# A change to a kernel

A Trainium2 kernel in raw Bass. Each change is traced through the code before it is run; then its result is given, and at the end why.

## The inputs

From the reference program:

~~~python
kernel_name = 'mk_seq_postln_d1_jaxref_r8_bf76f9'
_drawn_inputs = setup_inputs
def setup_inputs(seed: int=0):
    np.random.seed(seed)
    _w = jnp.asarray
    def _L0_attn_setup():
        import jax, jax.numpy as jnp
        import numpy as np
        DIM = 128
        HEADS = 16
        HEAD_DIM = DIM // HEADS
        FEAT = 32
        B, N = (4, 512)
        def _elu1(x):
            return jnp.where(x > 0, x + 1.0, jnp.exp(x))
        key = jax.random.key(seed)
        k_x, k_qkv, k_proj, k_wo, k_bo = jax.random.split(key, 5)
        x = jax.random.normal(k_x, (B, N, DIM), dtype=jnp.float32)
        w_qkv = jax.random.normal(k_qkv, (DIM, 3 * DIM), dtype=jnp.float32) * (1.0 / np.sqrt(DIM))
        proj_matrix = jax.random.normal(k_proj, (HEADS, HEAD_DIM, FEAT), dtype=jnp.float32) * (1.0 / np.sqrt(HEAD_DIM))
        w_out = jax.random.normal(k_wo, (DIM, DIM), dtype=jnp.float32) * (1.0 / np.sqrt(DIM))
        b_out = jax.random.normal(k_bo, (DIM,), dtype=jnp.float32) * 0.01
        return {'x': x, 'w_qkv': w_qkv, 'proj_matrix': proj_matrix, 'w_out': w_out, 'b_out': b_out}
    _L0_attn_in = _L0_attn_setup()
    def _L0_ffn_setup():
        import jax, jax.numpy as jnp
        import numpy as np
        EPS = 1e-12
        def _l2norm(v):
            n = jnp.sqrt(jnp.sum(v * v, axis=-1, keepdims=True))
            return v / jnp.maximum(n, EPS)
        key = jax.random.key(seed)
        ks = jax.random.split(key, 6)
        B, S, D, F, E = (2, 256, 128, 512, 8)
        std = 0.02
        return {'x': jax.random.normal(ks[0], (B, S, D), jnp.float32), 'Wp': jax.random.normal(ks[1], (D, D), jnp.float32) * (1.0 / np.sqrt(D)), 'sim_matrix': jax.random.normal(ks[2], (E, D), jnp.float32) * std, 'temperature': jnp.asarray(1.0, jnp.float32), 'W1': jax.random.normal(ks[3], (E, D, F), jnp.float32) * (1.0 / np.sqrt(D)), 'b1': jnp.zeros((E, F), jnp.float32), 'W2': jax.random.normal(ks[4], (E, F, D), jnp.float32) * (1.0 / np.sqrt(F)), 'b2': jnp.zeros((E, D), jnp.float32)}
    _L0_ffn_in = _L0_ffn_setup()
    _d = {'L0_attn_x': _L0_attn_in['x'], 'L0_attn_w_qkv': _L0_attn_in['w_qkv'], 'L0_attn_proj_matrix': _L0_attn_in['proj_matrix'], 'L0_attn_w_out': _L0_attn_in['w_out'], 'L0_attn_b_out': _L0_attn_in['b_out'], 'L0_ffn_Wp': _L0_ffn_in['Wp'], 'L0_ffn_sim_matrix': _L0_ffn_in['sim_matrix'], 'L0_ffn_temperature': _L0_ffn_in['temperature'], 'L0_ffn_W1': _L0_ffn_in['W1'], 'L0_ffn_b1': _L0_ffn_in['b1'], 'L0_ffn_W2': _L0_ffn_in['W2'], 'L0_ffn_b2': _L0_ffn_in['b2']}
    _x0 = _d['L0_attn_x']
    _d['L0_attn_x'] = jax.random.normal(jax.random.fold_in(jax.random.key(seed), 1), (8, 512, 128), dtype=_x0.dtype)
    del _x0
    return _d
def setup_inputs(seed=0):
    import zlib
    import numpy as np
    out = dict(_drawn_inputs(seed))
    spreads = {'L0_ffn_b1': (0.0, 0.1), 'L0_ffn_b2': (0.0, 0.1)}
    factors = {}
    for name, (base, spread) in spreads.items():
        noise = np.random.default_rng([zlib.crc32(name.encode()), seed]).standard_normal(out[name].shape)
        drawn = base * np.exp(spread * noise) if base else spread * noise
        out[name] = jnp.asarray(drawn.astype(out[name].dtype))
    for name, factor in factors.items():
        out[name] = (out[name] * factor).astype(out[name].dtype)
    return out
~~~

## The kernel

This version passes the check below. Parts that the changes do not touch are left out, as marked.

~~~python
from contextlib import ExitStack
import concourse.bass as bass
from concourse import mybir
F32 = mybir.dt.float32
F32R = mybir.dt.float32r
BF16 = mybir.dt.bfloat16
U32 = mybir.dt.uint32
I32 = mybir.dt.int32
ALU = mybir.AluOpType
ACT = mybir.ActivationFunctionType
AX = mybir.AxisListType
def build_layer(nc, x, w_qkv, proj_matrix, w_out, b_out, wp, sim, temperature, w1, b1, w2, b2, out, comb_dram):
    SEQS, N, D = x.shape
    HEADS, HD, FEAT = proj_matrix.shape
    E, _, F = w1.shape
    P = 128
    T = N // P
    NF = HEADS * FEAT
    FC = NF // P
    HC = HEADS // FC
    VW = HD + 1
    KC = HC * VW
    CH = F // P
    GW = D + E
# ... lines 25 to 31 left out
    EARLY = 4
    N1 = -(-(2 * N * EARLY - E * (P - 1)) // P)
    N2 = NT - N1
    SEGS = SEQS * E
    BIG = 1.0e9
    MAGIC = 12582912.0
    HALF_UP = 127.0 / 128 - 63.5 / 128
    HALF_DOWN = -63.5 / 128
    CW = F + CH
    BW = CW + D
    XR = 16
    YR = 12
    LOOK = 4
    WR = 3
    XB = 4
# ... lines 47 to 56 stand in the diff
    C_AT = {0: 47, 1: 51, 2: 55, 3: 59, 4: 63, 5: 67, 6: 71}
    C_AGGR, C_SHIFT, C_ROWS, C_STORE = 6, 9, 10, 13
    with ExitStack() as ctx:
        def sb(name, shape, dt=F32):
            return ctx.enter_context(nc.sbuf_tensor(name, shape, dt))
        def sem(name):
            return ctx.enter_context(nc.semaphore(name))
        xs_dram = nc.dram_tensor("routed_rows", (E * CAP, XW), F32, kind="Internal").ap()
        y_dram = nc.dram_tensor("expert_rows", (PAIRS, D), F32, kind="Internal").ap()
        ident = sb("ident", [P, P])
        tri, ones_b = sb("tri", [P, P], BF16), sb("ones_b", [P, P], BF16)
        iota8 = sb("iota8", [P, T, 2, E])
        iota_i = sb("iota_i", [P, T, 2, E], I32)
        head_mask = sb("head_mask", [P, HEADS])
        kv_mask = sb("kv_mask", [P, HC])
# ... lines 72 to 94 left out
        gate_w = sb("gate_w", [P, GW])
# ... lines 96 to 106 left out
        q_feat = sb("q_feat", [P, FC, N])
        kv_t = sb("kv_t", [P, 2, HC, FEAT])
        kv_bd = sb("kv_bd", [P, FC, HC, VW])
# ... lines 110 to 112 left out
        attnT = sb("attnT", [P, N])
# ... lines 114 to 118 left out
        x2T = sb("x2T", [P, N])
# ... lines 120 to 127 left out
        member = sb("member", [P, T + 1, E], BF16)
        pos0 = sb("pos0", [P, SEQS + 1, E])
        pos = sb("pos", [P, T, E])
# ... lines 131 to 167 left out
        pair = [ctx.enter_context(nc.psum_tensor(f"pair{i}", [P, 2, N], F32)) for i in range(2)]
        B = [pair[0][:, 0, :], pair[0][:, 1, :], pair[1][:, 0, :], pair[1][:, 1, :]]
        B += [ctx.enter_context(nc.psum_tensor(f"bank{i}", [P, N], F32))[:, :] for i in range(4, 8)]
        s_in_qkv, s_in_wo, s_in_gate, s_in_bias, s_in_w2 = (
            sem("s_in_" + n) for n in ("qkv", "wo", "gate", "bias", "w2"))
        s_in_w1 = sem("s_in_w1")
        s_const = sem("s_const")
        s_dest = sem("s_dest")
# ... lines 176 to 181 left out
        s_gfold, s_gw = sem("s_gfold"), sem("s_gw")
        s_x_in = [sem(f"s_x_in{i}") for i in range(XB)]
        s_xT, s_xT_sb, s_xT_hi, s_xT_lo = sem("s_xT"), sem("s_xT_sb"), sem("s_xT_hi"), sem("s_xT_lo")
        s_v, s_v_sb = sem("s_v"), sem("s_v_sb")
# ... lines 186 to 190 left out
        s_x2T, s_x2T_sb = sem("s_x2T"), sem("s_x2T_sb")
        s_gate, s_sq, s_nc, s_in_norm = sem("s_gate"), sem("s_sq"), sem("s_nc"), sem("s_in_norm")
        s_scores, s_best, s_gap, s_tanh = sem("s_scores"), sem("s_best"), sem("s_gap"), sem("s_tanh")
        s_route, s_member, s_rank = sem("s_route"), sem("s_member"), sem("s_rank")
        s_pos, s_slots = sem("s_pos"), sem("s_slots")
        s_sc0, s_sc1, s_bump = sem("s_sc0"), sem("s_sc1"), sem("s_bump")
        s_list1, s_tab1 = sem("s_list1"), sem("s_tab1")
        s_list2, s_tab2, s_pad_row = sem("s_list2"), sem("s_tab2"), sem("s_pad_row")
        s_pads = sem("s_pads")
        s_xt = [sem(f"s_xt{i}") for i in range(XR)]
        s_tT, s_tT_sb = sem("s_tT"), sem("s_tT_sb")
        s_up, s_w1_t, s_gelu = sem("s_up"), sem("s_w1_t"), sem("s_gelu")
        s_down, s_y = sem("s_down"), sem("s_y")
        s_ysc = [sem(f"s_ysc{i}") for i in range(YR)]
        s_yb = [sem("s_yb0"), sem("s_yb1")]
        s_yb_last = [sem(f"s_yb_last{t}") for t in range(T)]
        s_z0, s_z, s_st2 = sem("s_z0"), sem("s_z"), sem("s_st2")
        s_ln2, s_rs2, s_nm2, s_norm = sem("s_ln2"), sem("s_rs2"), sem("s_nm2"), sem("s_norm")
        s_out = [sem(f"s_out{i}") for i in range(ZR)]
        x_view = x.rearrange("s (p t) d -> s p t d", t=T)
        out_view = out.rearrange("s (p t) d -> s p t d", t=T)
# ... lines 212 to 219 stand in the diff
        def listed(i):
            return (tab1, i) if i < N1 else (tab2, i - N1)
        def wait_listed(eng, i):
            if i == 0:
                eng.wait_ge(s_tab1, 1)
            if i == N1:
                eng.wait_ge(s_tab2, 1)
        block = ctx.enter_context(nc.Block())
        @block.sync
        def _(sp):
            def load_x(s):
                wait_if(sp, s_ln1, 4 * (s - XB) + 1)
                sp.dma_start(x_tok[:, s % XB, :, :], x_view[s]).then_inc(s_x_in[s % XB], 16)
            def load_tile(i):
# ... lines 234 to 307 left out
        def _(pool):
# ... lines 309 to 370 left out
            nc.gpsimd.memset(tri[:, :], 1.0).then_inc(s_dest, 1)
            nc.gpsimd.memset(ones_b[:, :], 1.0).then_inc(s_dest, 1)
            nc.gpsimd.memset(member[:, T, :], 0.0).then_inc(s_dest, 1)
# ... lines 374 to 384 left out
            nc.gpsimd.affine_select(out=tri[:, :], in_=tri[:, :], compare_op=ALU.is_gt, fill=0.0, base=0,
                                    pattern=[[1, P]], channel_multiplier=-1).then_inc(s_dest, 1)
            nc.gpsimd.tensor_copy(part_f[:, :], part_i[:, :]).then_inc(s_dest, 1)
            nc.gpsimd.tensor_copy(pos0[:, 0, :], e_cap[:, :]).then_inc(s_dest, 1)
# ... lines 389 to 428 left out
        def _(pe):
# ... lines 430 to 433 left out
            def transpose_x(s):
                pe.wait_ge(s_x_in[s % XB], 16 * (s // XB) + 16)
                for t in range(T):
                    mm = nc.tensor.transpose(B[4][:, cols(t)], x_tok[:, s % XB, t, :], ident[:, :])
                mm.then_inc(s_xT, 1)
            def values(s):
                pe.wait_ge(s_xT_sb, s + 1)
                for t in range(T):
                    mm = nc.tensor.matmul(B[4][:, cols(t)], xT[:, s % 2, cols(t)], wqkv_raw[:, 2 * D:3 * D],
                                          start=True, stop=True)
                mm.then_inc(s_v, 1)
            def keys(s, i, j):
# ... lines 446 to 449 left out
                t = cols(2 * i + j)
                mm = three(pair[1 - i][:, j, :], xT_hi[:, s % 2, t], xT_lo[:, s % 2, t], wk_hi[:, :], wk_lo[:, :])
                if j == 1:
                    mm.then_inc(s_pre, 1)
            def queries(s, i, j):
                if j == 0:
                    pe.wait_ge(s_relu, 4 * s + i + 1)
                c = cols(2 * i + j)
                mm = three(pair[1 - i][:, j, :], wq_hi[:, c], wq_lo[:, c], xT_hi[:, s % 2, :], xT_lo[:, s % 2, :])
                if j == 1:
                    mm.then_inc(s_pre, 1)
            def sum_keys_values(s, i):
                if i == 0:
                    pe.wait_ge(s_feat, 4 * s + 2)
                    pe.wait_ge(s_v_sb, s + 1)
                at = slice(i * P, i * P + P)
                for t in range(T):
                    for c in range(FC):
                        rows = slice(c * HC * HD, (c + 1) * HC * HD)
                        w = v_sb[:, t, rows] if i == 0 else ones_f[:, :]
                        mm = nc.tensor.matmul(B[5][rows, at], w, k_feat[:, t, cols(c)], start=(t == 0),
                                              stop=(t == T - 1), tile_position=(0, c * HC * HD))
                if i == 1:
                    mm.then_inc(s_kv, 1)
            def transpose_sums(s):
                pe.wait_ge(s_kv_t, s + 1)
                pe.wait_ge(s_relu, 4 * s + 3)
                for i in range(2):
                    mm = nc.tensor.transpose(B[3][:, cols(i)], kv_t[:, i, :, :].rearrange("p h f -> p (h f)"),
                                             ident[:, :])
                mm.then_inc(s_kv_ps, 1)
            def numerators(s, t):
# ... lines 482 to 492 stand in the diff
            def transpose_attn(s):
                pe.wait_ge(s_attn, 2 * s + 2)
                for t in range(T):
                    mm = nc.tensor.transpose(B[6][:, cols(t)], attn[:, t, :, :].rearrange("p h i -> p (h i)"),
                                             ident[:, :])
                mm.then_inc(s_aT, 1)
# ... lines 499 to 508 stand in the diff
                for t in range(T):
                    mm = nc.tensor.matmul(B[7][:, cols(t)], attnT[:, cols(t)], wo[:, :], start=False, stop=(t == T - 1))
                mm.then_inc(s_mix, 1)
            def transpose_x2(s):
                pe.wait_ge(s_x2, s + 1)
                for t in range(T):
                    mm = nc.tensor.transpose(B[6][:, cols(t)], x2[:, s * T + t, 0:D], ident[:, :])
                mm.then_inc(s_x2T, 1)
            def gate(s, half):
                if half == 0:
# ... lines 519 to 526 stand in the diff
                                          start=True, stop=True)
                if half == 1:
                    mm.then_inc(s_gate, 1)
            def rank(s):
# ... lines 531 to 540 stand in the diff
            def keep_warm(n, bank):
                for _ in range(n):
                    nc.tensor.transpose(bank[:, 0:P], ident[:, :], ident[:, :])
            pe.wait_ge(s_const, 10)
            keep_warm(4, B[0])
            pe.wait_ge(s_in_qkv, 32)
            for i in range(2):
                mm = nc.tensor.transpose(B[6][:, cols(i)], wqkv_raw[:, cols(i)], ident[:, :])
            mm.then_inc(s_wqkT_ps, 1)
            transpose_x(0)
            pe.wait_ge(s_wqkT, 1)
            pe.wait_ge(s_proj_bd, 1)
            for i in (1, 0):
                nc.tensor.matmul(B[7 if i else 5], wqkT[:, i, :], proj_bd[:, :, :].rearrange("p h f -> p (h f)"),
                                 start=True, stop=True).then_inc(s_fold, 1)
# ... lines 556 to 564 left out
            nc.tensor.matmul(B[6][:, P:P + E], sim_n[:, :], ident[0:E, 0:E], start=True, stop=True)
            nc.tensor.matmul(B[6][:, P + E:P + E + E * CH], b1_rows[:, :], ident[0:E * CH, 0:E * CH],
                             start=True, stop=True).then_inc(s_cols_ps, 1)
            pe.wait_ge(s_fold_lo, 2)
            for j in range(2):
                queries(0, 0, j)
            pe.wait_ge(s_v_sb, 1)
            transpose_x(1)
            queries(0, 1, 0)
            sum_keys_values(0, 0)
            queries(0, 1, 1)
            sum_keys_values(0, 1)
            pe.wait_ge(s_cols, 1)
            nc.tensor.matmul(B[7][:, 0:E], wp_raw[:, :], simT[:, :], start=True, stop=True).then_inc(s_gfold, 1)
            for s in range(1, SEQS):
# ... lines 580 to 602 stand in the diff
                    transpose_x(s + 1)
                queries(s, 1, 0)
# ... lines 605 to 611 stand in the diff
                nc.tensor.transpose(B[2][:, 0:P], xt[:, i % XR, 0:D], ident[:, :]).then_inc(s_tT, 1)
            def up(i):
                pe.wait_ge(s_w1_t, i + 1)
                pe.wait_ge(s_tT_sb, i + 1)
                wait_if(pe, s_gelu, i - 1)
                for c in range(CH):
                    mm = nc.tensor.matmul(B[i % 2][:, cols(c)], w1_t[:, i % WR, cols(c)], xtT[:, i % 2, :],
                                          start=True, stop=True)
                mm.then_inc(s_up, 1)
            def down(i):
                wait_listed(pe, i)
                tab, j = listed(i)
                offset = pe.value_load(tab[j:j + 1, 0:1], min_val=0, max_val=(E - 1) * F)
                pe.wait_ge(s_gelu, i + 1)
                wait_if(pe, s_y, i - 1)
                if i == 0:
                    pe.wait_ge(s_in_w2, 16)
                if i == 0:
                    pe.wait_ge(s_kv_bd, SEQS)
                if i == 1:
                    pe.wait_ge(s_attn, 2 * SEQS)
                for c in range(CH):
                    rows = w2_sb[:, c * D:]
                    mm = nc.tensor.matmul(B[3 + i % 2][:, 0:D], h[:, i % 2, cols(c)], rows[:, bass.ds(offset, D)],
                                          start=(c == 0), stop=(c == CH - 1))
# ... lines 637 to 656 stand in the diff
                    gate(SEQS - 1, 0)
                    gate(SEQS - 1, 1)
                if at == "rank7":
                    rank(SEQS - 1)
                if i < NT:
                    transpose_tile(i)
                if 0 <= i - 1 < NT:
                    up(i - 1)
                if 0 <= i - 2 < NT:
                    down(i - 2)
        @block.scalar
        def _(act):
            def load_table(function):
                nc.scalar.activation(table_probe[:, :], minus_half[:, 0:1], function)
            def take_x(s):
# ... lines 672 to 676 left out
            def exps(s, i):
                act.wait_ge(s_pre, 4 * s + i + 1)
                wait_if(act, s_feat, 4 * s + i - 1)
                src = pair[1 - i % 2][:, :, :].rearrange("p j n -> p (j n)")
                nc.scalar.activation(expo[:, i % 2, :], src, ACT.Exp)
                nc.scalar.activation(relu[:, i % 2, :], src, ACT.Relu).then_inc(s_relu, 1)
            def take_sums(s):
                act.wait_ge(s_kv_ps, s + 1)
                wait_if(act, s_num, 2 * s)
                sums = B[3][:, 0:2 * P].rearrange("p (k c j i) -> p k c j i", k=2, c=FC, j=HC)
                nc.scalar.activation(kv_bd[:, :, :, 0:HD], sums[:, 0, :, :, :], ACT.Copy)
                nc.scalar.activation(kv_bd[:, :, :, HD], sums[:, 1, :, :, 0], ACT.Copy).then_inc(s_kv_bd, 1)
            def attention_T(s):
                act.wait_ge(s_aT, s + 1)
                wait_if(act, s_mix, s)
                nc.scalar.activation(attnT[:, :], B[6], ACT.Copy).then_inc(s_attnT, 1)
            def take_x2(s):
                act.wait_ge(s_x2T, s + 1)
                wait_if(act, s_gate, s)
                nc.scalar.activation(x2T[:, :], B[6], ACT.Copy).then_inc(s_x2T_sb, 1)
            def square_norms(s):
                act.wait_ge(s_gate, s + 1)
                wait_if(act, s_nc, s)
                for t in range(T):
                    at = t % 2 * GW
                    ins = nc.scalar.activation(squares[:, t, :], B[7 if t < 2 else 5][:, at:at + D], ACT.Square,
# ... lines 703 to 714 left out
            nc.scalar.activation(wk_hi[:, :], B[7], ACT.Copy).then_inc(s_fold_hi, 1)
            act.wait_ge(s_fold, 2)
            nc.scalar.activation(wq_hi[:, :], B[5], ACT.Copy).then_inc(s_fold_hi, 1)
            exps(0, 0)
            exps(0, 1)
            act.wait_ge(s_cols_ps, 1)
            nc.scalar.activation(simT[:, :], B[6][:, P:P + E], ACT.Copy).then_inc(s_cols, 1)
            nc.scalar.activation(w1_sb[:, :, F:CW], B[6][:, P + E:P + E + E * CH].rearrange("p (e c) -> p e c", e=E),
                                 ACT.Copy).then_inc(s_b1_cols, 1)
            nc.scalar.activation(gate_w[:, 0:D], B[6][:, 0:D], ACT.Copy).then_inc(s_gw, 1)
            exps(0, 2)
            take_x(1)
            exps(0, 3)
            act.wait_ge(s_gfold, 1)
# ... lines 729 to 740 stand in the diff
                attention_T(r)
                exps(s, 2)
                if s + 1 < SEQS:
# ... lines 744 to 751 stand in the diff
                for c in range(CH):
                    ins = nc.scalar.activation(h[:, i % 2, cols(c)], B[i % 2][:, cols(c)], ACT.Gelu,
                                               bias=w1_t[:, i % WR, F + c:F + c + 1])
                ins.then_inc(s_gelu, 1)
            def last_rows(s, i):
                if i == 0:
                    act.wait_ge(s_nm2, s + 1)
                for t in (2 * i, 2 * i + 1):
                    ins = nc.scalar.activation(z[:, s % ZR, t, :], z[:, s % ZR, t, :], ACT.Identity,
                                               scale=rs2[:, s % 2, t:t + 1], bias=nm2[:, s % 2, t:t + 1])
# ... lines 762 to 770 stand in the diff
                if at == "x2T":
                    take_x2(SEQS - 1)
                if at == "squares7":
                    square_norms(SEQS - 1)
                if at == "tanh7":
                    gap_to_tanh(SEQS - 1)
                if 0 <= i - 1 < NT:
                    gelu(i - 1)
                for s in range(SEQS - 1):
                    if C_ROWS <= i - C_AT[s] < C_ROWS + 2:
                        last_rows(s, i - C_AT[s] - C_ROWS)
            for i in range(2):
                act.wait_ge(s_nm2, SEQS + i)
                last_rows(SEQS - 1, i)
        @block.vector
        def _(dve):
# ... lines 787 to 791 left out
            def take_values(s):
                dve.wait_ge(s_v, s + 1)
                wait_if(dve, s_kv, s)
                nc.vector.tensor_copy(v_sb[:, :, :].rearrange("p t d -> p (t d)"), B[4]).then_inc(s_v_sb, 1)
            def features(s, i):
                dve.wait_ge(s_relu, 4 * s + i + 1)
                if i < 2:
                    wait_if(dve, s_kv, s)
                    dst = k_feat[:, 2 * i:2 * i + 2, :]
                else:
                    wait_if(dve, s_num, s)
                    dst = q_feat[:, 2 * i - 4:2 * i - 2, :]
                nc.vector.scalar_tensor_tensor(
                    out=dst.rearrange("p j n -> p (j n)"), in0=expo[:, i % 2, :], scalar=1.0, in1=relu[:, i % 2, :],
                    op0=ALU.min, op1=ALU.add).then_inc(s_feat, 1)
            def mask_key_values(s):
                dve.wait_ge(s_kv, s + 1)
                wait_if(dve, s_kv_ps, s)
                nc.vector.tensor_tensor(kv_t[:, :, :, :],
                                        B[5][:, 0:2 * P].rearrange("p (k j f) -> p k j f", k=2, j=HC),
                                        kv_mask[:, :].unsqueeze(1).unsqueeze(3).broadcast_to([P, 2, HC, FEAT]),
                                        ALU.mult).then_inc(s_kv_t, 1)
# ... lines 814 to 820 stand in the diff
                dve.wait_ge(s_den, 4 * s + 2 * i + 1)
                nc.vector.reciprocal(inv_den[:, ts, :].rearrange("p t h -> p (t h)"),
                                     den[:, ts, :].rearrange("p t h -> p (t h)")).then_inc(s_den, 1)
                dve.wait_ge(s_den, 4 * s + 2 * i + 2)
                wait_if(dve, s_aT, s)
                nc.vector.tensor_tensor(
                    attn[:, ts, :, :].rearrange("p t h i -> p (t h) i"), v[:, :, 0:HD],
                    inv_den[:, ts, :].rearrange("p t h -> p (t h)").unsqueeze(2).broadcast_to([P, G, HD]), ALU.mult)\
                    .then_inc(s_attn, 1)
            def row_statistics(rows, stats, moments, biased, semaphore, base):
                for t in range(T):
                    ins = nc.vector.bn_stats(stats[:, t, :], rows(t))
                ins.then_inc(semaphore, 1)
                dve.wait_ge(semaphore, base + 1)
# ... lines 835 to 838 left out
                nc.vector.tensor_scalar(biased[:, :], moments[:, :, 1], LN_EPS, None, ALU.add).then_inc(semaphore, 1)
            def sum_and_statistics(s):
                dve.wait_ge(s_mix, s + 1)
                nc.vector.tensor_tensor(s1[:, :, :].rearrange("p t d -> p (t d)"), B[7],
                                        x_tok[:, s % XB, :, :].rearrange("p t d -> p (t d)"), ALU.add).then_inc(s_ln1, 1)
                dve.wait_ge(s_ln1, 4 * s + 1)
                row_statistics(lambda t: s1[:, t, :], st1, mv1, ve1, s_ln1, 4 * s + 1)
# ... lines 846 to 851 left out
            def guard_norms(s):
                dve.wait_ge(s_sq, s + 1)
                nc.vector.tensor_scalar(norm_c[:, :], norm_sq[:, :], NORM_EPS ** 2, None, ALU.max).then_inc(s_nc, 1)
            def top_two(s):
                dve.wait_ge(s_in_norm, s + 1)
                for i in range(2):
                    ins = nc.vector.tensor_tensor(
                        scores[:, 2 * i:2 * i + 2, :],
                        B[7 if i == 0 else 5][:, 0:2 * GW].rearrange("p (t g) -> p t g", g=GW)[:, :, D:GW],
                        inv_norm[:, 2 * i:2 * i + 2].unsqueeze(2).broadcast_to([P, 2, E]), ALU.mult)
                ins.then_inc(s_scores, 1)
                dve.wait_ge(s_scores, s + 1)
                for t in range(T):
                    ins = nc.vector.max(best[:, t, :], scores[:, t, :])
                ins.then_inc(s_best, 1)
                dve.wait_ge(s_best, s + 1)
                nc.vector.tensor_tensor(gap[:, :], best[:, :, 0], best[:, :, 1], ALU.subtract).then_inc(s_gap, 1)
                for t in range(T):
                    ins = nc.vector.max_index(best_i[:, t, :], best[:, t, :], scores[:, t, :])
                ins.then_inc(s_route, 1)
                dve.wait_ge(s_route, 2 * s + 1)
                nc.vector.tensor_tensor(chosen[:, :, :, :], iota8[:, :, :, :],
                                        best_i[:, :, 0:2].unsqueeze(3).broadcast_to([P, T, 2, E]), ALU.is_equal)\
                    .then_inc(s_route, 1)
                dve.wait_ge(s_route, 2 * s + 2)
                nc.vector.tensor_tensor(member[:, 0:T, :], chosen[:, :, 0, :], chosen[:, :, 1, :], ALU.add)\
                    .then_inc(s_member, 1)
            def weigh(s):
                dve.wait_ge(s_tanh, s + 1)
                nc.vector.tensor_scalar(probs[:, s, :, 0], gap_tanh[:, :], 0.5, 0.5, ALU.mult, ALU.add)
                nc.vector.tensor_scalar(probs[:, s, :, 1], gap_tanh[:, :], -0.5, 0.5, ALU.mult, ALU.add)
            def place(s):
# ... lines 884 to 892 stand in the diff
                                        pos[:, :, :].unsqueeze(2).broadcast_to([P, T, 2, E]), ALU.mult)\
                    .then_inc(s_pos, 1)
                dve.wait_ge(s_pos, 4 * s + 3)
                nc.vector.tensor_reduce(pos[:, :, 0:2], pick[:, :, :, :], AX.X, ALU.add).then_inc(s_pos, 1)
                dve.wait_ge(s_pos, 4 * s + 4)
                nc.vector.tensor_copy(slot_of[:, s, :, :], pos[:, :, 0:2]).then_inc(s_slots, 1)
            def first_list():
                dve.wait_ge(s_pos, 4 * (EARLY - 1) + 2)
                nc.vector.tensor_tensor(nf_a[:, :], pos0[:, EARLY, :], e_cap[:, :], ALU.subtract).then_inc(s_list1, 1)
                dve.wait_ge(s_list1, 1)
                nc.vector.tensor_scalar(nf_b[:, :], nf_a[:, :], 1.0 / P, HALF_DOWN, ALU.mult, ALU.add)\
                    .then_inc(s_list1, 1)
                dve.wait_ge(s_list1, 2)
                nc.vector.tensor_scalar(nf_a[:, :], nf_b[:, :], MAGIC, None, ALU.add).then_inc(s_list1, 1)
# ... lines 907 to 909 left out
                nc.vector.tensor_tensor_scan(c1[:, 1:E + 1], seg_one[:, 0:E], full[:, :], 0.0, ALU.mult, ALU.add)\
# ... lines 911 to 913 left out
                nc.vector.scalar_tensor_tensor(out=base1[:, :], in0=c1[:, 0:E], scalar=-float(P), in1=e_cap[:, :],
                                               op0=ALU.mult, op1=ALU.add).then_inc(s_list1, 1)
                nc.vector.tensor_scalar(nf_b[:, :], c1[:, 0:E], -1.0, float(N1), ALU.mult, ALU.add).then_inc(s_list1, 1)
# ... lines 917 to 924 left out
                nc.vector.tensor_reduce(sum1[:, :], val1[:, :, :], AX.X, ALU.add).then_inc(s_list1, 1)
# ... lines 926 to 928 left out
                nc.vector.scalar_tensor_tensor(out=tab1[:, 2:3], in0=part_f[:, :], scalar=float(P), in1=sum1[:, 1:2],
                                               op0=ALU.mult, op1=ALU.add).then_inc(s_list1, 1)
                dve.wait_ge(s_list1, 16)
                nc.vector.tensor_copy(tab1[:, 3:4], part_f[:, :]).then_inc(s_tab1, 1)
            def second_list(part):
                if part == 0:
                    nc.vector.tensor_tensor(cnt[:, :, :], pos0[:, :, :],
                                            e_cap[:, :].unsqueeze(1).broadcast_to([P, SEQS + 1, E]), ALU.subtract)\
                        .then_inc(s_list2, 1)
                    nc.vector.tensor_copy(pad_row[:, :], pos0[:, SEQS, :]).then_inc(s_pad_row, 1)
                    dve.wait_ge(s_list2, 1)
                    nc.vector.tensor_scalar(nt_a[:, :, :], cnt[:, :, :], 1.0 / P, HALF_UP, ALU.mult, ALU.add)\
                        .then_inc(s_list2, 1)
                if part == 1:
                    dve.wait_ge(s_list2, 2)
                    nc.vector.tensor_scalar(cnt[:, :, :], nt_a[:, :, :], MAGIC, None, ALU.add).then_inc(s_list2, 1)
# ... lines 945 to 949 left out
                if part == 2:
# ... lines 951 to 954 left out
                    nc.vector.tensor_tensor_scan(c2[:, 1:SEGS + 1], seg_one[:, :], seg[:, :], 0.0, ALU.mult, ALU.add)\
# ... lines 956 to 961 left out
                if part == 4:
                    dve.wait_ge(s_list2, 8)
                    nc.vector.scalar_tensor_tensor(
                        out=base2[:, 0:SEGS].rearrange("p (s e) -> p s e", e=E),
                        in0=rel2[:, :].rearrange("p (s e) -> p s e", e=E), scalar=float(P),
                        in1=e_cap[:, :].unsqueeze(1).broadcast_to([P, SEQS, E]), op0=ALU.mult, op1=ALU.add)\
                        .then_inc(s_list2, 1)
                    nc.vector.scalar_tensor_tensor(out=base2[:, SEGS:SEGS + 1], in0=part_f[:, :], scalar=-float(P),
                                                   in1=pos0[:, SEQS, E - 1:E], op0=ALU.mult, op1=ALU.add)\
# ... lines 971 to 973 left out
                if part == 5:
# ... lines 975 to 980 left out
                    nc.vector.tensor_reduce(sum2[:, :], val2[:, :, :], AX.X, ALU.add).then_inc(s_list2, 1)
                if part == 6:
# ... lines 983 to 985 left out
                    nc.vector.scalar_tensor_tensor(out=tab2[:, 2:3], in0=part_f[:, :], scalar=float(P), in1=sum2[:, 1:2],
                                                   op0=ALU.mult, op1=ALU.add).then_inc(s_list2, 1)
# ... lines 988 to 994 left out
            nc.vector.tensor_reduce(kv_mask[:, :], head_mask[:, :].rearrange("p (c j) -> p j c", c=FC), AX.X, ALU.add)\
# ... lines 996 to 1000 left out
            nc.vector.tensor_reduce(sim_s[:, 3:4], sim_sq[:, :], AX.X, ALU.add).then_inc(s_sim, 1)
# ... lines 1002 to 1006 left out
            take_values(0)
            dve.wait_ge(s_fold_hi, 2)
            nc.vector.tensor_tensor(wq_lo[:, :], B[5], wq_hi[:, :].bitcast(F32), ALU.subtract).then_inc(s_fold_lo, 1)
            dve.wait_ge(s_sim, 4)
            dve.wait_ge(s_sim_root, 1)
            nc.vector.tensor_scalar(sim_n[:, :], sim_raw[:, :], sim_s[:, 2:3], inv_temp[:, :], ALU.mult, ALU.mult)\
                .then_inc(s_sim, 1)
            features(0, 0)
            features(0, 1)
            features(0, 2)
            x_low(1)
            features(0, 3)
            dve.wait_ge(s_kv_mask, 1)
            mask_key_values(0)
# ... lines 1021 to 1044 stand in the diff
            def take_tile(i):
                dve.wait_ge(s_tT, i + 1)
                wait_if(dve, s_up, i - 1)
                nc.vector.tensor_copy(xtT[:, i % 2, :], B[2][:, 0:P]).then_inc(s_tT_sb, 1)
            def take_w1(i):
                wait_listed(dve, i)
                tab, j = listed(i)
                shift[i] = dve.value_load(tab[j:j + 1, 1:2], min_val=0, max_val=(E - 1) * BW)
                if i == 0:
                    dve.wait_ge(s_in_w1, 16)
                    dve.wait_ge(s_b1_cols, 1)
                wait_if(dve, s_gelu, i - WR + 1)
                nc.vector.tensor_copy(w1_t[:, i % WR, :], w1_flat[:, bass.ds(shift[i], CW)]).then_inc(s_w1_t, 1)
            def take_y(i):
                dve.wait_ge(s_down, i + 1)
# ... lines 1060 to 1064 left out
                nc.vector.tensor_tensor(y_sb[:, i % YR, :], B[3 + i % 2][:, 0:D], flat[:, bass.ds(shift[i], D)], ALU.add)\
                    .then_inc(s_y, 1)
                del shift[i]
            def weigh_first(s, t):
# ... lines 1069 to 1074 left out
                nc.vector.scalar_tensor_tensor(
                    out=z[:, s % ZR, t, :], in0=yb[:, s % 2, t, 0, :], scalar=probs[:, s, t, 0:1],
                    in1=x2[:, s * T + t, 0:D], op0=ALU.mult, op1=ALU.add).then_inc(s_z0, 1)
            def weigh_second(s, t):
                dve.wait_ge(s_z0, T * s + t + 1)
                nc.vector.scalar_tensor_tensor(
                    out=z[:, s % ZR, t, :], in0=yb[:, s % 2, t, 1, :], scalar=probs[:, s, t, 1:2],
                    in1=z[:, s % ZR, t, :], op0=ALU.mult, op1=ALU.add).then_inc(s_z, 1)
# ... lines 1083 to 1085 left out
            def last_moments(s):
# ... lines 1087 to 1092 left out
                nc.vector.tensor_scalar(ve2[:, s % 2, :], mv2[:, s % 2, :, 1], LN_EPS, None, ALU.add).then_inc(s_ln2, 1)
            def shift_rows(s):
                dve.wait_ge(s_rs2, s + 1)
                nc.vector.scalar_tensor_tensor(out=nm2[:, s % 2, :], in0=mv2[:, s % 2, :, 0], scalar=-1.0, in1=rs2[:, s % 2, :],
                                               op0=ALU.mult, op1=ALU.mult).then_inc(s_nm2, 1)
            def blend(s, k):
                if 0 <= k < T:
                    weigh_first(s, k)
                if 0 <= k - 1 < T:
                    weigh_second(s, k - 1)
                if 0 <= k - 2 < T:
                    last_stats(s, k - 2)
                if k == C_AGGR:
                    last_moments(s)
                if k == C_SHIFT:
# ... lines 1108 to 1122 stand in the diff
                if at == "guard7":
                    guard_norms(SEQS - 1)
                if at == "top7":
                    top_two(SEQS - 1)
                if at == "place7":
                    place(SEQS - 1)
                if i in LIST_AT:
                    second_list(LIST_AT.index(i))
                if at == "weigh7":
                    weigh(SEQS - 1)
                if 0 <= i - 3 < NT:
                    take_y(i - 3)
                if i < NT:
                    take_tile(i)
                    take_w1(i)
                for s in range(SEQS - 1):
                    blend(s, i - C_AT[s])
            def last_half(i):
# ... lines 1141 to 1147 left out
                nc.vector.tensor_scalar(ve2[:, s % 2, ts], mv2[:, s % 2, ts, 1], LN_EPS, None, ALU.add)\
# ... lines 1149 to 1195 left out
~~~

## The check

Each version is built for the chip and then run in the instruction-level simulator with its race detector on. The run must end, and the outputs must be finite and agree with the reference within bounds. A version can fail by a data race, a semaphore race, a deadlock, NaN or inf, wrong values, a read of memory that it has not written, or a refusal by the build. The simulator fills memory that was never written with NaN and refuses most reads of bytes that still belong to an earlier tile.

## Change 1, to the kernel above

~~~diff
--- before.py
+++ after.py
@@ -47,10 +47,10 @@
     ZR = 4
     def last_tile(s):
         return min(2 * N // P * (max(s, EARLY - 1) + 1) + E - 1, NT - 1)
-    PE_TAIL = {0: "gate6_num", 1: "num", 2: "attnT", 3: "rank6_mix", 6: "x2T", 7: "gate7", 10: "rank7"}
-    ACT_TAIL = {1: "squares6", 2: "attnT", 4: "tanh6", 6: "x2T", 7: "squares7", 10: "tanh7"}
-    DVE_TAIL = {1: "guard6_heads", 2: "heads_top6", 3: "route6_stats", 5: "rows", 8: "guard7", 9: "top7", 10: "place7",
-                18: "weigh7"}
+    PE_TAIL = {0: "x2T6_num", 1: "gate6_num", 2: "attnT", 3: "mix", 4: "rank6", 6: "x2T", 7: "gate7", 10: "rank7"}
+    ACT_TAIL = {2: "squares6_attnT", 4: "tanh6", 6: "x2T", 7: "squares7", 10: "tanh7"}
+    DVE_TAIL = {1: "heads", 2: "heads_guard6", 3: "top6", 4: "stats_place6", 5: "rows", 8: "guard7", 9: "top7",
+                10: "place7", 18: "weigh7"}
     LIST_AT = (11, 12, 13, 14, 15, 16, 17)
     PADS_AT = 15
     Y_EARLY = 5
@@ -212,8 +212,7 @@
         y_view = y_dram.rearrange("(s p t k) d -> s p t k d", p=P, t=T, k=2)
         def cols(t):
             return slice(t * P, (t + 1) * P)
-        def rank_bank(s):
-            return B[7] if s < SEQS - 2 else B[5]
+        counts = B[5][:, 2 * GW:2 * GW + (T + 1) * E]
         def wait_if(eng, semaphore, value):
             if value > 0:
                 eng.wait_ge(semaphore, value)
@@ -482,11 +481,13 @@
                 if t == 0:
                     pe.wait_ge(s_feat, 4 * s + 4)
                     pe.wait_ge(s_kv_bd, s + 1)
-                if t == 2 and s + 1 < SEQS:
-                    pe.wait_ge(s_v_sb, s + 2)
+                    if s + 1 < SEQS:
+                        pe.wait_ge(s_v_sb, s + 2)
+                if t == 2:
+                    wait_if(pe, s_x2T_sb, s)
                 for c in range(FC):
                     at = (t % 2 * FC + c) * KC
-                    mm = nc.tensor.matmul(B[6 if t < 2 else 4][:, at:at + KC], q_feat[:, c, cols(t)],
+                    mm = nc.tensor.matmul(B[4 if t < 2 else 6][:, at:at + KC], q_feat[:, c, cols(t)],
                                           kv_bd[:, c, :, :], start=True, stop=True)
                 if t % 2 == 1:
                     mm.then_inc(s_num, 1)
@@ -499,10 +500,7 @@
             def mix_heads(s):
                 if s == 0:
                     pe.wait_ge(s_in_wo, 32)
-                if s < SEQS - 1:
-                    wait_if(pe, s_pos, 4 * (s - 1) + 2)
-                else:
-                    pe.wait_ge(s_scores, s)
+                wait_if(pe, s_scores, s)
                 nc.tensor.matmul(B[7], ones_row[:, :], bo[:, :].unsqueeze(1).broadcast_to([1, T, D]),
                                  start=True, stop=False)
                 pe.wait_ge(s_attnT, s + 1)
@@ -519,8 +517,6 @@
                     pe.wait_ge(s_x2T_sb, s + 1)
                 else:
                     pe.wait_ge(s_kv_t, min(s + 2, SEQS))
-                    if s == SEQS - 1:
-                        pe.wait_ge(s_pos, 4 * (s - 1) + 2)
                 for t in (2 * half, 2 * half + 1):
                     at = t % 2 * GW
                     mm = nc.tensor.matmul(B[7 if t < 2 else 5][:, at:at + GW], x2T[:, cols(t)], gate_w[:, :],
@@ -531,10 +527,10 @@
                 pe.wait_ge(s_member, s + 1)
                 pe.wait_ge(s_dest, 15)
                 W = (T + 1) * E
-                nc.tensor.matmul(rank_bank(s)[:, 0:W], tri[:, :], member[:, :, :].rearrange("p t e -> p (t e)"),
+                nc.tensor.matmul(counts, tri[:, :], member[:, :, :].rearrange("p t e -> p (t e)"),
                                  start=True, stop=False)
                 for t in range(T):
-                    mm = nc.tensor.matmul(rank_bank(s)[:, (t + 1) * E:W], ones_b[:, :],
+                    mm = nc.tensor.matmul(counts[:, (t + 1) * E:W], ones_b[:, :],
                                           member[:, t:t + 1, :].broadcast_to([P, T - t, E]),
                                           start=False, stop=(t == T - 1))
                 mm.then_inc(s_rank, 1)
@@ -580,23 +576,25 @@
                 r, q = s - 1, s - 2
                 values(s)
                 transpose_sums(r)
-                if s == 1:
-                    pe.wait_ge(s_gw, 2)
-                if q >= 0:
-                    gate(q, 0)
-                    gate(q, 1)
                 keys(s, 0, 0)
+                if q >= 0:
+                    transpose_x2(q)
                 numerators(r, 0)
                 keys(s, 0, 1)
                 numerators(r, 1)
+                if s == 1:
+                    pe.wait_ge(s_gw, 2)
+                if q >= 0:
+                    gate(q, 0)
+                    gate(q, 1)
                 keys(s, 1, 0)
                 numerators(r, 2)
                 keys(s, 1, 1)
                 numerators(r, 3)
-                if q >= 0:
-                    rank(q)
                 queries(s, 0, 0)
                 queries(s, 0, 1)
+                if q >= 0:
+                    rank(q)
                 transpose_attn(r)
                 mix_heads(r)
                 if s + 1 < SEQS:
@@ -605,7 +603,6 @@
                 sum_keys_values(s, 0)
                 queries(s, 1, 1)
                 sum_keys_values(s, 1)
-                transpose_x2(r)
             def transpose_tile(i):
                 pe.wait_ge(s_xt[i % XR], 16 * (i // XR) + 16)
                 wait_if(pe, s_tT_sb, i)
@@ -637,20 +634,22 @@
                 mm.then_inc(s_down, 1)
             for i in range(NT + 2):
                 at = PE_TAIL.get(i)
+                if at == "x2T6_num":
+                    transpose_sums(SEQS - 1)
+                    transpose_x2(SEQS - 2)
+                    numerators(SEQS - 1, 0)
+                    numerators(SEQS - 1, 1)
                 if at == "gate6_num":
-                    transpose_sums(SEQS - 1)
                     gate(SEQS - 2, 0)
                     gate(SEQS - 2, 1)
-                    numerators(SEQS - 1, 0)
-                    numerators(SEQS - 1, 1)
-                if at == "num":
                     numerators(SEQS - 1, 2)
                     numerators(SEQS - 1, 3)
                 if at == "attnT":
                     transpose_attn(SEQS - 1)
-                if at == "rank6_mix":
+                if at == "mix":
+                    mix_heads(SEQS - 1)
+                if at == "rank6":
                     rank(SEQS - 2)
-                    mix_heads(SEQS - 1)
                 if at == "x2T":
                     transpose_x2(SEQS - 1)
                 if at == "gate7":
@@ -729,12 +728,12 @@
             nc.scalar.activation(gate_w[:, D:GW], B[7][:, 0:E], ACT.Copy).then_inc(s_gw, 1)
             for s in range(1, SEQS):
                 r, q = s - 1, s - 2
+                take_sums(r)
                 if q >= 0:
                     take_x2(q)
-                take_sums(r)
+                exps(s, 0)
                 if q >= 0:
                     square_norms(q)
-                exps(s, 0)
                 exps(s, 1)
                 if q >= 0:
                     gap_to_tanh(q)
@@ -744,8 +743,8 @@
                     take_x(s + 1)
                 exps(s, 3)
             load_table(ACT.Gelu)
+            take_sums(SEQS - 1)
             take_x2(SEQS - 2)
-            take_sums(SEQS - 1)
             def gelu(i):
                 act.wait_ge(s_up, i + 1)
                 wait_if(act, s_down, i - 1)
@@ -762,9 +761,8 @@
                 ins.then_inc(s_norm, 1)
             for i in range(NT + 14):
                 at = ACT_TAIL.get(i)
-                if at == "squares6":
+                if at == "squares6_attnT":
                     square_norms(SEQS - 2)
-                if at == "attnT":
                     attention_T(SEQS - 1)
                 if at == "tanh6":
                     gap_to_tanh(SEQS - 2)
@@ -814,7 +812,7 @@
             def normalize_heads(s, i):
                 G = 2 * HEADS
                 ts = slice(2 * i, 2 * i + 2)
-                v = B[6 if i == 0 else 4][:, 0:G * VW].rearrange("p (g i) -> p g i", i=VW)
+                v = B[4 if i == 0 else 6][:, 0:G * VW].rearrange("p (g i) -> p g i", i=VW)
                 dve.wait_ge(s_num, 2 * s + i + 1)
                 nc.vector.tensor_scalar(den[:, ts, :].rearrange("p t h -> p (t h)"), v[:, :, HD], DEN_EPS, None, ALU.add)\
                     .then_inc(s_den, 1)
@@ -884,9 +882,9 @@
                 dve.wait_ge(s_rank, s + 1)
                 if s == 0:
                     dve.wait_ge(s_dest, 18)
-                nc.vector.tensor_tensor(pos[:, :, :], rank_bank(s)[:, 0:T * E].rearrange("p (t e) -> p t e", e=E),
+                nc.vector.tensor_tensor(pos[:, :, :], counts[:, 0:T * E].rearrange("p (t e) -> p t e", e=E),
                                         pos0[:, s:s + 1, :].broadcast_to([P, T, E]), ALU.add).then_inc(s_pos, 1)
-                nc.vector.tensor_tensor(pos0[:, s + 1, :], rank_bank(s)[:, T * E:(T + 1) * E], pos0[:, s, :], ALU.add)\
+                nc.vector.tensor_tensor(pos0[:, s + 1, :], counts[:, T * E:(T + 1) * E], pos0[:, s, :], ALU.add)\
                     .then_inc(s_pos, 1)
                 dve.wait_ge(s_pos, 4 * s + 2)
                 nc.vector.tensor_tensor(pick[:, :, :, :], chosen[:, :, :, :],
@@ -1021,24 +1019,25 @@
             for s in range(1, SEQS):
                 r, q = s - 1, s - 2
                 take_values(s)
-                if q >= 0:
-                    guard_norms(q)
-                    top_two(q)
                 normalize_heads(r, 0)
                 features(s, 0)
+                if q >= 0:
+                    guard_norms(q)
                 normalize_heads(r, 1)
                 if q >= 0:
+                    top_two(q)
+                features(s, 1)
+                sum_and_statistics(r)
+                if q >= 0:
                     place(q)
-                features(s, 1)
-                if q >= 0:
-                    weigh(q)
-                sum_and_statistics(r)
                 features(s, 2)
                 if s + 1 < SEQS:
                     x_low(s + 1)
+                if q >= 0:
+                    weigh(q)
+                mask_key_values(s)
                 norm_rows(r)
                 features(s, 3)
-                mask_key_values(s)
                 if q == EARLY - 1:
                     first_list()
             shift = {}
@@ -1108,15 +1107,16 @@
                     shift_rows(s)
             for i in range(NT + 14):
                 at = DVE_TAIL.get(i)
-                if at == "guard6_heads":
+                if at == "heads":
+                    normalize_heads(SEQS - 1, 0)
+                if at == "heads_guard6":
                     guard_norms(SEQS - 2)
-                    normalize_heads(SEQS - 1, 0)
-                if at == "heads_top6":
                     normalize_heads(SEQS - 1, 1)
+                if at == "top6":
                     top_two(SEQS - 2)
-                if at == "route6_stats":
+                if at == "stats_place6":
+                    sum_and_statistics(SEQS - 1)
                     place(SEQS - 2)
-                    sum_and_statistics(SEQS - 1)
                 if at == "rows":
                     norm_rows(SEQS - 1)
                     weigh(SEQS - 2)
~~~

### Trace

1. The diff, hunk by hunk.
- Tail tables: the positions of sequence 6 and 7 work move in `PE_TAIL`, `ACT_TAIL`, `DVE_TAIL`.
- `rank_bank` becomes `counts = B[5][:, 2*GW:2*GW+(T+1)*E]`. With T=4, E=8, GW=136 that is columns 272:312 of bank 5.
- `numerators`: t<2 goes to B[4], t>=2 to B[6]. The `s_v_sb` wait moves to t==0, and t==2 gains `s_x2T_sb >= s`.
- `mix_heads`: its waits become `s_scores >= s`.
- `gate`: loses the `s_pos` wait for the last sequence.
- `rank`: targets `counts`.
- PE loop: `transpose_x2(q)`, `gate(q)` and `rank(q)` move; `transpose_x2(r)` leaves the end.
- PE tail: regrouped.
- ACT loop and tail: `take_sums` before `take_x2`, `square_norms` after `exps(s,0)`, squares6 at i=2.
- DVE: `normalize_heads` banks swap and `place` reads `counts`. In the loop `place(q)` falls after `features(s,1)` and `sum_and_statistics(r)`, and `mask_key_values(s)` before `norm_rows(r)`. The tail is regrouped.

2. Bank 4. `values(s)` writes it and `take_values(s)` reads it, raising `s_v_sb` to s+1. `numerators(r,0)` now waits `s_v_sb >= r+2 = s+1` before writing. `normalize_heads(r,0)` reads it. The next writer, `transpose_x(s+1)`, follows `transpose_attn(r)`, which waits `s_attn >= 2r+2`. For r=7 the wait is skipped, but `sum_keys_values(7,0)` already waited `s_v_sb >= 8`. `down(1)` waits `s_attn >= 16`. Bank 4 closes.

3. Bank 6. At s=2, `transpose_x2(0)` overwrites the transposed attention of sequence 0. `mix_heads(0)` waited `s_attnT >= 1`, so ACT has read it. `numerators(1,2)` waits `s_x2T_sb >= 1`, given by `take_x2(0)`. At r=7 the value is 7, from `take_x2(6)`. At s=1 no x2T exists (value 0), and the setup read for `gate_w` is covered by `s_gw >= 2`, which still precedes `numerators(0,2)`. Closed.

4. Bank 7. `gate(q,0)` follows `transpose_x2(q)`, which waits `s_x2 >= q+1`; `sum_and_statistics(q)` has therefore read the mix. `mix_heads(r)` waits `s_scores >= r = q+1`, so the score reads are over. ACT's square reads precede `guard_norms(q)` and so `top_two(q)`. With counts gone from this bank, the dropped `s_pos` wait has nothing left to protect here.

5. Bank 5, gates and counts. `gate(q,1)` waits `s_kv_t >= q+2 = s`, set by `mask_key_values(r)` in DVE iteration r. That call follows `place(q-1)` in the new order, and DVE is a strict FIFO whose `place` chain waits on its own `s_pos`. `rank(q)` waits `s_member >= q+1`, after `top_two(q)`, so no gate reader remains. For `gate(7,1)`, the chain `s_x2 >= 8` from `norm_rows(7)` at DVE i=5 follows `place(6)` at i=4. These orders hold. Columns 272:312 lie inside the 512-column bank and outside 0:272.

6. Bank 5, counts against the next sums. What does `sum_keys_values(s,0)` wait for after `rank(q)`? Take s=2, q=0, r=1. PE issues `rank(0)`, `transpose_attn(1)` (`s_attn >= 4`), `mix_heads(1)` (`s_scores >= 1`, `s_attnT >= 2`), `transpose_x(3)` (`s_x_in`), `queries(2,1,0)` (`s_relu >= 10`), then `sum_keys_values(2,0)`:
`pe.wait_ge(s_feat, 4 * s + 2)` = 10 and `s_v_sb >= 3`.
The tenth `s_feat` is `features(2,1)`.
DVE now runs `top_two(0)`, `features(2,1)`, `sum_and_statistics(1)`, `place(0)`. The reads of `counts` in `place(0)` come after the increment that releases PE. Previously `place(q)` stood before `features(s,1)`, which gave the order.

7. Could another wait supply it? `s_attnT` comes from ACT `attention_T(r)`, which follows `gap_to_tanh(q)` and so needs `s_gap` of `top_two(q)`, but no `s_pos` of q. `s_x_in` for sequence s+1 needs `s_ln1` of sequence s-3. `queries(s,1,1)` has no wait. No wait by PE before either sum requires `s_pos` of q. `place(q)` waits only for `s_rank` and never for `s_kv`. So neither side is held.

8. Are the two in fact near in time? Once `s_mix` rises, DVE runs a 512-column add from PSUM, four `bn_stats`, aggregation and the add of LN_EPS, then `place(q)`. PE runs four transposes and the `queries(s,1,0)` products, then 16 matmuls into `B[5][rows, at]`, then more queries and 16 more. The two spans are of similar length, and overlap is likely in at least one of s=2..7.

9. Does this corrupt bytes? The sums take columns 0:256 and the counts 272:312. `start=True` clears written-bits, not data, and the rank group is finished. The values survive by address. The Trainium skill's PSUM page, however, states that a TensorE write and a VectorE read in one bank and quadrant collide even on disjoint columns, and that ordering must be by bank and quadrant. The sums with `tile_position=(0, c*HC*HD)` cover all four quadrants (c=0..3 at rows 0, 32, 64, 96), and `place` reads all 128 partitions. This is an unordered bank conflict, for q=0..5.

10. Other DVE buffers. `top_two(q+1)` rewrites `member`, `chosen` and `gap` after `place(q)` waited `s_rank` and its own `s_pos` and `weigh(q)` waited `s_tanh`, both in the earlier iteration. `first_list` at q=3 follows `place(3)`. `norm_sq` is guarded by `s_nc`. These close.

11. Deadlock. `mask_key_values(s)` needs `s_kv` from the sums, which need only `s_feat` 4s+2, already given. `numerators(r,2)` needs `take_x2(q)`, which ACT runs after `take_sums(r)`; PE issues its transpose before. ACT `square_norms(q)` needs `gate(q,1)`, which precedes the second keys on PE. Tail: PE i=1 numerators feed DVE i=2; ACT i=2 squares feed `guard_norms(6)`; `normalize_heads(7,1)` feeds `transpose_attn(7)` at PE i=2, then `attention_T(7)`. At i=3, `mix_heads(7)` waits for `top_two(6)`, which stands first in DVE i=3. At i=4, `rank(6)` feeds `place(6)`. No cycle appears. The Pool stream's lines are left out.

12. Weighing. Bytes, values and progress all hold in the printed lines. The one open fault is bank 5: `place(q)` reads `counts` with nothing holding back `sum_keys_values(s,·)`, because it slipped behind `features(s,1)`. It is first possible at s=2. The remaining doubt is whether the check counts disjoint columns in one bank as a conflict; it names bank conflicts as races, so the forecast is a race.

Verdict before the run: it fails with a data race (chance of passing: 30 in 100).

### Result

The version failed with a data race.

~~~text
PsumBankConflict: PSUM bank conflict (core 0): DVE READ(bank5) and the earlier PE WRITE(bank5) both use PSUM bank 5, partitions 0-31, and nothing orders them: the earlier instruction is PE instruction #266 and engine DVE is only synchronized with PE instructions through #239.
Prior Instruction I-2322 :  PE Matmult out=[dt.float32@bank5_set+128:[[512, 32], [1, 128]]] in=[dt.float32@k_feat_set:[[2048, 128], [1, 128]], dt.float32@ones_f_set:[[32, 128], [1, 32]]] start_tensor_calc=True stop_tensor_calc=False tile_size=(128, 32) tile_position=(0, 0) 
Current Instruction I-7311 : DVE TensorTensor wait:S[s_dest]>=18 out=[dt.float32@pos_set:[[32, 128], [1, 32]]] in=[dt.float32@bank5_set+272:[[512, 128], [1, 32]], dt.float32@pos0_set:[[72, 128], [0, 4], [1, 8]]] op=AluOpType.add  update:S[s_pos]++1
~~~

## Trying a fix

Step 6 of the trace found this fault. The DVE read at bank5+272 with `s_dest` >= 18 is `place(0)`; the PE write at bank5+128 with `ones_f` is `sum_keys_values(2, 1)`, PE #266, beyond #239. The sums need a wait for both `counts` reads, `s_pos` >= 4q+2; this keeps the new DVE order.

~~~diff
--- before.py
+++ after.py
@@ -462,4 +462,6 @@
                     pe.wait_ge(s_feat, 4 * s + 2)
                     pe.wait_ge(s_v_sb, s + 1)
+                    if s >= 2:
+                        pe.wait_ge(s_pos, 4 * (s - 2) + 2)
                 at = slice(i * P, i * P + P)
                 for t in range(T):
~~~

`place(s - 2)` raises `s_pos` to 4(s-2)+2 with its second read of `counts`, so both sums of s = 2 to 7 follow the reads. It needs only `rank(s - 2)` and `mix_heads(s - 1)`, which PE issues before the sums, so no cycle forms. Later `s_pos` increments follow the counted ones on DVE. The tail's `place(6)` precedes `norm_rows(7)`, which releases `gate(7, 1)`. What remains is a second fault in left-out lines that the first one hid. Chance of passing: 88 in 100.

The patched version passed the check.

The run confirms that the wait orders both `counts` reads before the sums; the patched version was not run on a chip. It cures the fault and keeps the change's order, giving up the overlap of `sum_and_statistics(s - 1)` and of the `counts` reads of `place(s - 2)` with `sum_keys_values(s, 0)` and what PE issues after it. The forecast's "It needs only" is false: `place(0)` also has `dve.wait_ge(s_dest, 18)`. Some of the lines that raise `s_dest` are left out, so on that wait the absence of a cycle rests on the run, which ended. `place(q)` ahead of `features(s, 1)` would also order them.

## Why change 1 failed

Rule, from the Trainium skill's PSUM page: a PE write and a DVE read in one bank and quadrant must be ordered, even on disjoint columns. Before the change `rank_bank` gave B[7] for sequences 0 to 5, and `mix_heads` waited on `s_pos` before it wrote there. On a chip an overlap would give an error status and mostly wrong data for the colliding reader (not run).

The trace in hindsight. The forecast was right, by the right cause; steps 6, 7 and 9 decided it. Six slips. Step 6, "Previously `place(q)` stood before `features(s,1)`, which gave the order": for q=0..5 the counts were in B[7], guarded by the `s_pos` wait in `mix_heads`. Step 7, "waits only for `s_rank`": `place(0)` also waits `s_dest` 18, and `place` waits on its own `s_pos`; neither orders the sums. Step 12, "Bytes, values and progress all hold": the PSUM page says colliding reads mostly return wrong data, which also undoes "The values survive by address" in step 9. Step 12 also says of the check that "it names bank conflicts as races": the printed check lists a data race and never mentions bank conflicts. Step 11 says that the sums "need only `s_feat` 4s+2": they also wait for `s_v_sb` s+1, as step 6 lists, and `take_values(s)` gives it first in the DVE iteration, so no cycle follows. Step 8 on timing was a guess, and part of step 7 on `gap_to_tanh` rested on left-out lines. The result settles the doubt on disjoint columns: the checker objects. The patched version's pass shows no second fault under the check.

To carry over. When a change moves a PSUM result to another bank or moves its reader later on its queue, find the bank's next writer and check that some wait before it on its queue covers that reader, by bank and quadrant rather than by column.
